# A change to a kernel

A Trainium2 kernel in raw Bass. Each change is traced through the code before it is run; then its result is given, and at the end why.

## The inputs

From the reference program:

~~~python
kernel_name = 'mk_seq_preln_d2_jaxref_r8_0d22b3'
~~~

The reference program's inputs, by name, type and shape:

~~~text
L0_attn_x: float32 [8, 512, 128]
L0_attn_Wq: float32 [128, 128]
L0_attn_Wk: float32 [128, 128]
L0_attn_Wv: float32 [128, 128]
L0_attn_Wbeta: float32 [128, 16]
L0_attn_Wg: float32 [128, 128]
L0_attn_Wout: float32 [128, 128]
L0_attn_ln_g: float32 [128]
L0_attn_ln_b: float32 [128]
L0_ffn_rw1: float32 [128, 512]
L0_ffn_rb1: float32 [512]
L0_ffn_rw2: float32 [512, 8]
L0_ffn_rb2: float32 [8]
L0_ffn_ew1: float32 [8, 128, 512]
L0_ffn_eb1: float32 [8, 512]
L0_ffn_ew2: float32 [8, 512, 128]
L0_ffn_eb2: float32 [8, 128]
L1_attn_ln_w: float32 [128]
L1_attn_ln_b: float32 [128]
L1_attn_Wq: float32 [128, 64]
L1_attn_Wk: float32 [128, 64]
L1_attn_Wv: float32 [128, 128]
L1_attn_gk_w1: float32 [128, 16]
L1_attn_gk_w2: float32 [16, 64]
L1_attn_gk_b2: float32 [64]
L1_attn_Wg: float32 [128, 128]
L1_attn_rms_w: float32 [8]
L1_attn_Wo: float32 [128, 128]
L1_attn_W1: float32 [128, 256]
L1_attn_b1: float32 [256]
L1_attn_W2: float32 [256, 128]
L1_attn_b2: float32 [128]
L1_ffn_router_w: float32 [128, 16]
L1_ffn_router_b: float32 [16]
L1_ffn_w1: float32 [16, 128, 256]
L1_ffn_b1: float32 [16, 256]
L1_ffn_w2: float32 [16, 256, 128]
L1_ffn_b2: float32 [16, 128]
~~~

## The kernel

This version passes the check below. Parts that the changes do not touch are left out, as marked.

~~~python
import concourse.bass as bass
from concourse import mybir
from contextlib import ExitStack
class Steps:
    def __init__(self, eng, sem):
        self.eng, self.sem, self.count = eng, sem, 0
    def done(self, ins):
        ins.then_inc(self.sem, 1)
        self.count += 1
        self.eng.wait_ge(self.sem, self.count)
class LoopSteps:
    def __init__(self, eng, sem, base, per_round):
        self.eng, self.sem, self.base, self.per_round, self.value = eng, sem, base, per_round, 0
    def round(self, r, earlier=0):
        self.value = r * self.per_round + (self.base + earlier)
    def done(self, ins):
        ins.then_inc(self.sem, 1)
        self.value = self.value + 1
        self.eng.wait_ge(self.sem, self.value)
def build(nc, I, out):
    f32, f16, i32, u32 = mybir.dt.float32, mybir.dt.float16, mybir.dt.int32, mybir.dt.uint32
# ... lines 22 to 24 left out
    MUL, ADD, SUB, MAX = ALU.mult, ALU.add, ALU.subtract, ALU.max
    B, T, C = I["L0_attn_x"].shape
    NT = T // 128
    TILES = B * NT
    H = 16
    D = C // H
    DK = 4
    E0, TOP0, CAP, HC0 = 8, 2, 512, 4
    ROWS = E0 * CAP
# ... lines 34 to 37 left out
    bts = bass.ts
    ctx = ExitStack()
    with ctx:
        def sb(name, shape, dt=f32):
            return ctx.enter_context(nc.sbuf_tensor(name, shape, dt))
        def sem(name):
            return ctx.enter_context(nc.semaphore(name))
        resid = sb("resid", [128, TILES, C])
        A = [sb(f"A{n}", [128, B * T]) for n in range(1, 8)]
        A1, A2, A3, A4, A5, A6, A7 = A
        scratch = sb("scratch", [128, 11 * 1024])
        def carve(k, n=1):
            return scratch[:, k * 1024:(k + n) * 1024]
        ident = sb("ident", [128, 128])
        ones = sb("ones", [128, 128])
        center = sb("center", [128, 128])
        ones16 = sb("ones16", [128, 128], f16)
        tri = sb("tri", [128, 128], f16)
        headsum = sb("headsum", [128, 240])
# ... lines 57 to 63 stand in the diff
        epsc = sb("epsc", [128, 1])
        rows = sb("rows", [76, 128])
        cols = sb("cols", [128, 76])
        brow = sb("brow", [1, 152])
        bcast = sb("bcast", [128, 152])
# ... lines 69 to 75 stand in the diff
        u_kq = sb("u_kq", [128, 2, 64])
        u_v, u_g, u_o = (sb(n, [128, 128]) for n in ("u_v", "u_g", "u_o"))
        u_gk1, u_gk2 = sb("u_gk1", [128, 16]), sb("u_gk2", [16, 64])
        u_1, u_2 = sb("u_1", [128, 256]), sb("u_2", [128, 2, C])
        u_r = sb("u_r", [128, E1])
        mb2 = sb("mb2", [E1, C])
        stats = sb("stats", [128, TILES, 6])
        mean = sb("mean", [128, TILES])
        var = sb("var", [128, TILES])
        rstd = sb("rstd", [128, TILES])
# ... lines 86 to 91 stand in the diff
        disp = nc.dram_tensor("disp", (ROWS, C), f32).ap()
        eo_rows = nc.dram_tensor("eo_rows", (ROWS, C), f32).ap()
        HEAD = 4
# ... lines 95 to 113 stand in the diff
                   "rms_mm", "rms_spread", "proj_o1", "tr11", "hid11_mm", "mlp_mm", "tr12", "lg12_mm"],
        }
        signals = {n: sem(n) for v in SIGNALS.values() for n in v}
        def S(name):
            return signals[name]
        def start_signals(eng, who):
            for n in SIGNALS[who]:
                eng.sem_inc(S(n), HEAD)
        s_x = [sem(f"x_loaded{k}") for k in range(2)]
        stage_done, s_w0, s_w, s_wm0, s_wm1, s_out = (
# ... lines 124 to 129 stand in the diff
        s_disp = [sem(f"disp_loaded{k}") for k in range(E0 // 2)]
        s_gathered = [sem(f"eo_gathered{u}") for u in range(2)]
        s_ln_high, s_log = sem("gate_ln_then_high"), sem("gate_log")
        s_routed = sem("layer1_routed")
        s_carried = sem("waits_carried")
        s_dve, s_links = sem("dve_steps"), sem("dve_loop_steps")
# ... lines 136 to 145 stand in the diff
            for b in range(2):
                body(b, b % 2, b == 0, False, 0)
            with eng.Fori(1, B // 2 - 1) as i:
                for u in range(2):
                    body(2 * i + u, u, False, False, i)
            for b in range(B - 2, B):
# ... lines 152 to 160 stand in the diff
        xd = A5[:, :].rearrange("p (n c) -> p n c", c=C)
        eo = A4[:, :].rearrange("p (n c) -> p n c", c=C)
        e0w1 = A6[:, :].rearrange("p (e h) -> p e h", e=E0)
        e0w2 = A7[:, :].rearrange("p (e i c) -> p e i c", e=E0, c=C)
        z = A1[:, :].rearrange("p (n c) -> p n c", c=C)
        v1, sg1 = A3, A4
        kq_hl = A2[:, :].bitcast(f16).rearrange("p (s n) -> p s n", s=2)
        gate = A5[:, 0:2048]
        gate_hl = A5[:, 2048:4096].bitcast(f16).rearrange("p (s n) -> p s n", s=2)
        o1 = A3
        x_hl = A2[:, :].bitcast(f16).rearrange("p (s n) -> p s n", s=2)
# ... lines 172 to 174 left out
        w2_hl = A4[:, :].bitcast(f16).rearrange("p (s n) -> p s n", s=2)
        xn = [carve(0)[:, u * 512:(u + 1) * 512].rearrange("p (n c) -> p n c", c=C) for u in range(2)]
        xT = [carve(1)[:, u * 512:(u + 1) * 512] for u in range(2)]
        def halves(k):
            return [carve(k)[:, u * 512:(u + 1) * 512] for u in range(2)]
        sgm = halves(2)
        def pair(k):
            return carve(k).rearrange("p (j t) -> p j t", j=2)
        cs = [pair(0), pair(1)]
        kk = [pair(2), pair(3)]
        decay = [pair(4), pair(5)]
# ... lines 186 to 191 stand in the diff
        sqk = halves(6)
        nrm = carve(7)
        rn = carve(8)
        hid = [carve(2 * u + 2, 2).rearrange("p (i t) -> p i t", i=4) for u in range(2)]
        cstage = carve(2)[:, 0:64].rearrange("p (n e) -> p n e", n=4)
        cT = carve(2)[0:16, 512:1024]
        g1s = carve(7)[0:16, 0:512]
        hT2 = halves(8)
        h_full = [carve(n) for n in range(2)]
        h_high = [carve(4 + n)[:, 0:512].bitcast(f16) for n in range(4)]
        h_low = [carve(4 + n)[:, 512:1024].bitcast(f16) for n in range(4)]
# ... lines 203 to 235 left out
        def _(sp):
# ... lines 237 to 275 left out
            load(u_2[:, :, :], I["L1_attn_W2"].rearrange("(i p) c -> p i c", p=128))
            load(u_r[:, :], I["L1_ffn_router_w"])
            load(mb2[:, :], I["L1_ffn_b2"])
            assert count == W_LOADS
# ... lines 280 to 286 stand in the diff
            dv, ev = (v.rearrange("(n p) c -> p n c", p=128) for v in (disp, eo_rows))
            for k in range(E0 // 2):
                sp.dma_start(xd[:, bts(k, 2 * NT), :], dv[:, bts(k, 2 * NT), :]).then_inc(s_disp[k], 16)
# ... lines 290 to 296 stand in the diff
            ov = out.rearrange("b (n p) c -> b p n c", p=128)
            for b in range(B):
                sp.wait_ge(S("m1_acc"), at((b + 1) * E1 - 1))
                sp.dma_start(ov[b], resid[:, b * NT:(b + 1) * NT, :]).then_inc(s_out, 16)
            sp.wait_ge(s_out, 16 * B)
        @block.gpsimd
        def _(pool):
            start_signals(pool, "pool")
            st = Steps(pool, s_pool)
            pool.memset(epsc[:, :], EPS)
            pool.memset(carve(10), 0.0)
            pool.memset(ident[:, :], 0.0)
            pool.memset(ones[:, :], 1.0)
            pool.memset(center[:, :], -1.0 / C)
            pool.memset(tri[:, :], 1.0)
            pool.memset(ones16[:, :], 1.0)
            pool.memset(headsum[:, :], 1.0)
# ... lines 314 to 320 stand in the diff
            sel(out=ident[:, :], in_=ident[:, :], compare_op=ALU.not_equal, fill=1.0, base=0,
                pattern=[[-1, 128]], channel_multiplier=1)
            sel(out=center[:, :], in_=center[:, :], compare_op=ALU.not_equal, fill=1.0 - 1.0 / C, base=0,
                pattern=[[-1, 128]], channel_multiplier=1)
            sel(out=tri[:, :], in_=tri[:, :], compare_op=ALU.is_gt, fill=0.0, base=0,
                pattern=[[1, 128]], channel_multiplier=-1)
            sel(out=headsum[:, :], in_=headsum[:, :], compare_op=ALU.is_ge, fill=0.0, base=112 * D,
                pattern=[[-D, 240]], channel_multiplier=1)
            sel(out=expand[:, :, :].rearrange("p b (h i) -> p b h i", i=D),
                in_=expand[:, :, :].rearrange("p b (h i) -> p b h i", i=D),
                compare_op=ALU.not_equal, fill=1.0, base=0, pattern=[[-H, B], [-1, H], [0, D]], channel_multiplier=1)
# ... lines 332 to 340 stand in the diff
                    compare_op=ALU.not_equal, fill=1.0, base=-64 * u, pattern=[[-1, DK], [-DK, H], [0, D]],
                    channel_multiplier=1)
            st.done(pool.tensor_copy(iota[:, :], iota_i[:, :]))
            sel(out=headsum[:, :], in_=headsum[:, :], compare_op=ALU.is_ge, fill=0.0, base=D - 1 - 112 * D,
# ... lines 345 to 358 stand in the diff
                    pool.tensor_tensor(prod[n % 2][:, 0, :], prod[n % 2][:, 0, :], prod[n % 2][:, 1, :],
                                       ADD).then_inc(S("r_pair"), 1)
                for b in range(B):
                    for p in range(pairs):
                        n = layer[0] + b * pairs + p
                        pool.wait_ge(S("r_coef"), at(n))
                        pool.wait_ge(S("r_scanned"), at(n, 2))
                        pool.tensor_tensor(cbuf[p % 2], cs[p % 2],
                                           v[:, bts(b, T)].unsqueeze(1).to_broadcast([128, 2, T]),
                                           MUL).then_inc(S("r_c"), 1)
# ... lines 369 to 376 stand in the diff
                pool.wait_ge(S("proj_o"), at(b, 2))
                pool.tensor_tensor(yg[u], y[u], sg0[:, bts(b, T)], MUL).then_inc(S("yg_ready"), 1)
            stage_end(pool, 4)
            pool.wait_ge(s_zeroed, 16 * (ROWS * C // (128 * 1024)))
            for b in range(B):
                pool.wait_ge(S("slots"), at(b))
                pool.wait_ge(S("xn5_kept"), at(b))
                for t in range(b * NT, (b + 1) * NT):
                    for k in range(TOP0):
                        pool.indirect_dma_start(out=disp[:, :], in_=xn5[:, t, :], in_offset=None,
                                                out_offset=bass.IndirectOffsetOnAxis(ap=slot_to[:, k, t:t + 1], axis=0),
                                                bounds_check=ROWS - 1, oob_is_err=False).then_inc(s_scattered, 16)
# ... lines 389 to 409 left out
            for b in range(B):
                xs, zs = resid[:, bts(b, NT), :], z[:, bts(b, NT), :]
                st.done(pool.tensor_tensor(xs, xs, zs, ADD))
                pool.tensor_tensor(xs, xs, bcast[:, 24:152].unsqueeze(1).to_broadcast([128, NT, C]),
                                   ADD).then_inc(S("x_b2"), 1)
# ... lines 415 to 418 left out
            for n in range(B * E1):
                pool.wait_ge(S("m1_high"), at(n))
                pool.wait_ge(S("m1_out_mm"), at(n, 4))
                pool.tensor_tensor(h_low[n % 4], h_full[n % 2], h_high[n % 4], SUB).then_inc(S("m1_low"), 1)
            pool.drain().then_inc(stage_done, 1)
        @block.scalar
        def _(act):
            A_ = nc.scalar.activation
            def norm_std(n):
                act.wait_ge(s_var, n + 1)
                A_(rstd[:, :], var[:, :], ACT.Sqrt, bias=epsc[:, 0:1]).then_inc(s_std, 1)
# ... lines 430 to 433 left out
            def xT_copy(b, u):
                act.wait_ge(S("tr1"), at(b))
                act.wait_ge(S("proj_v"), at(b, 2))
                A_(xT[u], bank(u), ACT.Copy).then_inc(S("xT1"), 1)
            def stage1(b, u, first, last, i):
                c = bts(b, T)
# ... lines 440 to 495 stand in the diff
                A_(o0[:, bts(b, T)], bank(b % 2), ACT.Copy)
                A_(sq[b % 2], bank(b % 2), ACT.Square).then_inc(S("o_sq"), 1)
            act.wait_ge(S("o_var"), at(B - 1))
            A_(nrm[0:B, 0:512], bank(2)[0:B, :], ACT.Sqrt, bias=epsc[0:B, 0:1]).then_inc(s_nrm, 1)
            norm_std(1)
            stage_end(act, 4)
            def xT5_copy(b, u):
                act.wait_ge(S("tr5"), at(b))
                A_(xT[u], bank(u), ACT.Copy).then_inc(S("xT5"), 1)
                act.wait_ge(S("xn5"), at(b))
                wait_apart(act)
                A_(xn5[:, bts(b, NT), :], xn[u], ACT.Copy).then_inc(S("xn5_kept"), 1)
            def router_hidden(b, u):
                act.wait_ge(S("lgT5_mm"), at(b, 2))
                for h in range(HC0):
                    act.wait_ge(S("hid5_mm"), at(b * HC0 + h))
                    A_(hid[u][:, h, :], bank(2 + h), ACT.Relu,
                       bias=cols[:, RB1 + h:RB1 + h + 1]).then_inc(S("hid5"), 1)
            def stage5(b, u, first, last, i):
# ... lines 515 to 518 left out
                A_(lg5_T, bank(6)[0:E0, :], ACT.Copy).then_inc(S("lg5_T"), 1)
# ... lines 520 to 531 left out
            def hidden0(e):
                act.wait_ge(S("m0_out_mm"), at(e, 2))
                for h in range(HC0):
                    n = e * HC0 + h
                    act.wait_ge(S("m0_hid_mm"), at(n))
                    A_(hid[e % 2][:, h, :], bank(2 + h), ACT.Relu,
                       bias=cols[:, EB1 + n:EB1 + n + 1]).then_inc(S("m0_hid"), 1)
# ... lines 539 to 549 left out
            def make_h(b, u):
# ... lines 551 to 553 left out
                for t in range(NT):
                    g = b * NT + t
                    last = A_(xn[u][:, t, :], z[:, g, :], ACT.Identity, scale=rstd[:, bass.ds(g, 1)],
                              bias=mean[:, bass.ds(g, 1)])
                last.then_inc(S("xn7"), 1)
            def hT_copy(b, u):
                act.wait_ge(S("tr7"), at(b))
                A_(xT[u], bank(u), ACT.Identity, scale=cols[:, LNW1:LNW1 + 1],
                   bias=cols[:, LNB1:LNB1 + 1]).then_inc(S("hT7"), 1)
            def stage7(b, u, first, last, i):
                half = slice(64 * u, 64 * u + 64)
# ... lines 565 to 580 left out
                A_(gate[half, bts(i, T)], bank(5)[half, :], ACT.Identity,
                   bias=cols[half, GKB:GKB + 1]).then_inc(S("gk_copied"), 1)
# ... lines 583 to 591 left out
            st = Steps(act, s_act)
# ... lines 593 to 622 left out
            def hT2_copy(b, u):
                act.wait_ge(S("tr11"), at(b))
                act.wait_ge(S("hid11_mm"), at(2 * b + 1, 4))
                A_(hT2[u], bank(u), ACT.Identity, scale=cols[:, LNW1:LNW1 + 1],
                   bias=cols[:, LNB1:LNB1 + 1]).then_inc(S("hT11"), 1)
            def stage11(b, u, first, last, i):
                act.wait_ge(S("mlp_mm"), at(b, 2))
                for h in range(2):
                    act.wait_ge(S("hid11_mm"), at(2 * b + h))
                    A_(hid[u][:, h, :], bank(2 + h), ACT.Gelu,
                       bias=cols[:, AB1 + h:AB1 + h + 1]).then_inc(S("hid11"), 1)
# ... lines 634 to 665 left out
            with act.Fori(0, B) as b:
                for e in range(E1):
                    n = b * E1 + e
                    act.wait_ge(S("m1_low"), at(n, 2))
                    for h in range(HC1):
                        act.wait_ge(S("m1_hid_mm"), at(n * HC1 + h))
                        A_(h_full[e % 2][:, h * T:(h + 1) * T], bank((e * HC1 + h) % 4), ACT.Gelu, scale=1.0 / SCALE,
                           bias=cols[:, MB1 + e * HC1 + h:MB1 + e * HC1 + h + 1]).then_inc(S("m1_hid"), 1)
# ... lines 674 to 682 left out
        def _(dve):
            V = nc.vector
            TT, TS, STT = V.tensor_tensor, V.tensor_scalar, V.scalar_tensor_tensor
# ... lines 686 to 689 left out
            def norm_scalars(st, n):
# ... lines 691 to 696 left out
                STT(out=var[:, :], in0=var[:, :], scalar=1.0 / C, in1=tmpb[:, :], op0=MUL, op1=ADD).then_inc(s_var, 1)
                dve.wait_ge(s_std, n + 1)
                st.done(V.reciprocal(rstd[:, :], rstd[:, :]))
            def normalise(dst, src, b):
                for t in range(NT):
                    g = b * NT + t
                    last = TS(dst(t), src[:, g, :], mean[:, bass.ds(g, 1)], rstd[:, bass.ds(g, 1)], SUB, MUL)
                return last
            start_signals(dve, "dve")
            st = Steps(dve, s_dve)
            for half in range(2):
                dve.wait_ge(s_x[half], 16 * (B // 2))
                with dve.Fori(half * (B // 4), (half + 1) * (B // 4)) as i:
                    for u in range(2):
                        tile_stats(resid, 2 * i + u).then_inc(S("stats"), 1)
            dve.wait_ge(S("stats"), at(B - 1))
# ... lines 713 to 720 stand in the diff
                normalise(lambda t: xn[u][:, t, :], src, b).then_inc(S(ready), 1)
            def stage1(b, u, first, last, i):
                c = bts(b, T)
                if there(b, 2):
                    xn_ahead(b + 2, u, resid, "tr1", "xn1")
# ... lines 726 to 763 stand in the diff
                for j in range(2):
                    last = V.tensor_tensor_scan(out=state[:, j, :], data0=decays[:, j, :], data1=cbuf[p % 2][:, j, :],
                                                initial=0.0, op0=MUL, op1=ADD)
                last.then_inc(S("r_scanned"), 1)
            def read_out(layer, n, p):
                dve.wait_ge(S("r_scanned"), at(n))
# ... lines 770 to 791 stand in the diff
                u = b % 2
                dve.wait_ge(S(proj), at(b))
                xs = dst[:, b * NT:(b + 1) * NT, :]
                TT(xs, xs, bank(5 + u).rearrange("p (n c) -> p n c", c=C), ADD).then_inc(S(added), 1)
                dve.wait_ge(S(added), at(b))
                tile_stats(dst, b).then_inc(S("stats"), 1)
            for b in range(B):
                u = b % 2
                dve.wait_ge(S("o_spread"), at(b))
                dve.wait_ge(S("yg_ready"), at(b, 2))
                TT(y[u], o0[:, bts(b, T)], bank(3 + u), MUL).then_inc(S("y_raw"), 1)
                dve.wait_ge(S("y_raw"), at(b))
                TS(y[u], y[u], cols[:, LNG:LNG + 1], cols[:, LNB:LNB + 1], MUL, ADD).then_inc(S("y_ready"), 1)
# ... lines 805 to 807 left out
            dve.wait_ge(S("stats"), at(2 * B - 1))
# ... lines 809 to 812 left out
            def route(b, u):
                links.round(b)
                dve.wait_ge(S("lg5_mm"), at(b))
                TT(lg5[u], bank(6)[:, 0:NT * E0].rearrange("p (n e) -> p n e", e=E0),
                   bcast[:, 0:E0].unsqueeze(1).to_broadcast([128, NT, E0]), ADD).then_inc(S("lg5_added"), 1)
# ... lines 818 to 973 left out
                tile_stats(resid, b).then_inc(S("stats"), 1)
# ... lines 975 to 1026 left out
            with dve.Fori(0, B) as b:
                for e in range(E1):
# ... lines 1029 to 1036 left out
                    if e == 6:
# ... lines 1038 to 1040 left out
                        TT(xs, xs, bank(7).rearrange("p (n c) -> p n c", c=C), ADD).then_inc(S("m1_bias"), 1)
                        dve.wait_ge(S("m1_bias"), at(b))
            dve.drain().then_inc(stage_done, 1)
        @block.tensor
        def _(pe):
            def mm(o, l, r, start=True, stop=True):
                return nc.tensor.matmul(o, l, r, start=start, stop=stop)
# ... lines 1048 to 1062 left out
                pe.wait_ge(S(ready), at(b))
                pe.wait_ge(S(copied), at(b, 2))
                transposes(bank(u), xn[u]).then_inc(S(done), 1)
            def stage1(b, u, first, last, i):
                if not last:
# ... lines 1068 to 1104 stand in the diff
                if p == 0:
# ... lines 1106 to 1142 stand in the diff
            variance(B - 1)
            pe.wait_ge(s_rn, 3)
            def project0(b):
                u = b % 2
                pe.wait_ge(S("yg_ready"), at(b))
                pe.wait_ge(S("x_added"), at(b, 2))
                tokens_out(bank(5 + u), yg[u], w_o[:, :]).then_inc(S("proj_o"), 1)
            for b in range(B):
                pe.wait_ge(S("y_raw"), at(b, 2))
                mm(bank(3 + b % 2), spread[:, b, :], rn[0:B, 0:512]).then_inc(S("o_spread"), 1)
# ... lines 1153 to 1167 left out
            def router_hidden(b, u):
                pe.wait_ge(S("xT5"), at(b))
                for h in range(HC0):
                    pe.wait_ge(S("hid5"), at(b * HC0 + h, HC0))
                    mm(bank(2 + h), tile(w_r1, h), xT[u]).then_inc(S("hid5_mm"), 1)
# ... lines 1173 to 1250 left out
            def recur1(b, half, u, first=False, last=False):
                P = DK // 2
                for p in range(P):
                    n = b * P + (LAYER1[0] + p)
                    pe.wait_ge(S("r_scanned"), at(n, 1))
                    picked_pair(2, lambda j: pickg[:, u, 2 * p + j, :], gate_hl, half).then_inc(S("r1_e"), 1)
# ... lines 1257 to 1260 left out
                    pe.wait_ge(S("r_prod"), at(n, 1))
                    picked_pair(4, lambda j: pickg[:, 1, 2 * p + j, :], kq_hl, b).then_inc(S("r_q"), 1)
# ... lines 1263 to 1267 left out
            recur1(0, 0, 0, first=True)
            recur1(1, 0, 1)
            with pe.Fori(1, B // 2 - 1) as i:
# ... lines 1271 to 1273 left out
            recur1(B - 1, B // 2 - 1, 1, last=True)
            sum_up(LAYER1, B - 1, DK // 2 - 1, 1, DK // 2)
            stage_end(pe, 9)
            for b in range(B):
                pe.wait_ge(S("o1_sq"), at(b))
                mm(bank(0), headsum[:, 112 - H * b:240 - H * b], sq[b % 2],
                   start=b == 0, stop=b == B - 1).then_inc(S("rms_mm"), 1)
            pe.wait_ge(s_rn, 4)
            def project1(b):
                u = b % 2
                pe.wait_ge(S("yg1_ready"), at(b))
                pe.wait_ge(S("z_added"), at(b, 2))
                tokens_out(bank(5 + u), yg[u], u_o[:, :]).then_inc(S("proj_o1"), 1)
            for b in range(B):
                pe.wait_ge(S("y1_raw"), at(b, 2))
                mm(bank(3 + b % 2), expand[:, b, :], rn[:, 0:512]).then_inc(S("rms_spread"), 1)
# ... lines 1290 to 1301 left out
            def stage11(b, u, first, last, i):
                pe.wait_ge(S("hT11"), at(b))
                for h in range(2):
                    pe.wait_ge(S("hid11"), at(2 * b + h, 2))
                    mm(bank(2 + h), tile(u_1, h), hT2[u]).then_inc(S("hid11_mm"), 1)
# ... lines 1307 to 1336 left out
            def outputs1(b, e):
# ... lines 1338 to 1340 left out
                for t in range(NT):
                    for k, (sh, sw) in enumerate(PARTS):
                        for h in range(HC1):
                            w = slice((e * HC1 + h) * 128, (e * HC1 + h) * 128 + 128)
                            part = (h_high, h_low)[sh][e % 4][:, h * T + t * 128:h * T + t * 128 + 128]
# ... lines 1346 to 1398 left out
~~~

## The check

Each version is built for the chip and then run in the instruction-level simulator with its race detector on. The run must end, and the outputs must be finite and agree with the reference within bounds. A version can fail by a data race, a semaphore race, a deadlock, NaN or inf, wrong values, a read of memory that it has not written, or a refusal by the build. The simulator fills memory that was never written with NaN and refuses most reads of bytes that still belong to an earlier tile.

## Change 1, to the kernel above

~~~diff
--- before.py
+++ after.py
@@ -57,7 +57,6 @@
         expand = sb("expand", [128, B, 128])
         meanrow = sb("meanrow", [128, 15])
         spread = sb("spread", [8, B, 128])
-        pick = sb("pick", [128, D, 128], f16)
         pickg = sb("pickg", [128, 2, DK, 128], f16)
         iota_i = sb("iota_i", [128, E1], i32)
         iota = sb("iota", [128, E1])
@@ -69,7 +68,6 @@
         LNG, LNB, RB1, EB1, LNW1, LNB1, AB1, MB1, GKB, RMSW = 0, 1, 2, 6, 38, 39, 40, 42, 74, 75
         w_q, w_k, w_v, w_g, w_o = (sb(n, [128, 128]) for n in ("w_q", "w_k", "w_v", "w_g", "w_o"))
         w_b = sb("w_b", [128, H])
-        w_brep = sb("w_brep", [128, 128])
         w_r1 = sb("w_r1", [128, 512])
         w_r2 = sb("w_r2", [128, HC0, E0])
         eb2 = sb("eb2", [E0, C])
@@ -86,6 +84,7 @@
         tmpa = sb("tmpa", [128, TILES])
         tmpb = sb("tmpb", [128, TILES])
         coef1 = sb("coef", [128, TILES, E1])
+        nr = sb("nr", [128, 3, T])
         PS = ctx.enter_context(nc.psum_tensor("PS", [128, 8, 512], f32))
         def bank(n, k=1):
             return PS[:, n, :] if k == 1 else PS[:, n:n + k, :]
@@ -95,19 +94,18 @@
         def at(n, k=0):
             return n + (HEAD + 1 - k)
         SIGNALS = {
-            "pool": ["bk_ready", "m1_low", "r_c", "r_pair", "yg_ready", "x_b2"],
-            "act": ["xT1", "q_copied", "k_copied", "beta", "sgm1", "sq_k", "q_high", "bk_high",
-                    "r_coef", "r0_decay", "r_o", "o_sq", "xT5", "hid5",
+            "pool": ["kk_pool", "r0_c", "m1_low", "r_c", "r_pair", "yg_ready", "x_b2"],
+            "act": ["xT1", "q_copied", "k_copied", "beta", "sgm1", "sq_head",
+                    "r0_decay", "r_coef", "r_o", "o_sq", "xT5", "hid5",
                     "xn5_kept", "lg5_T", "xdT", "m0_hid", "x_std", "m1_cs", "m1_cT", "m1_hid", "m1_high",
                     "xn7", "hT7", "kq_high", "v_copied7", "g1", "gk_copied", "sg_7", "o1_sq", "hT11", "hid11", "w_high",
                     "xs12", "x_high"],
-            "dve": ["stats", "xn1", "v_copied", "sg_1", "bk_in", "q_norm", "r0_kk", "r_scanned", "r_prod",
+            "dve": ["stats", "xn1", "v_copied", "sg_1", "bk_ready", "kk_dve", "r0_scanned", "r0_prod", "o_row", "r_scanned", "r_prod",
                     "y_raw", "y_ready", "x_added", "xn5", "lg5_added", "picked", "placed", "slots", "eo", "moe_added", "x_var",
                     "m1_bias", "m1_acc", "h_scalars", "kq_low",
                     "y1_raw", "yg1_ready", "z_added",
                     "xn11", "mlp_added", "xn12", "x_low", "lg12_added"],
-            "pe": ["tr1", "proj_q", "proj_k", "proj_b", "proj_g", "proj_v", "ss_k", "rk_mm", "rq_mm",
-                   "r0_bk", "r_q", "r_acc", "centred", "o_var", "o_spread", "proj_o",
+            "pe": ["tr1", "proj_q", "proj_k", "proj_b", "proj_g", "proj_v", "ss_head", "r0_acc", "r_q", "r_acc", "centred", "o_var", "o_spread", "proj_o",
                    "tr5", "hid5_mm", "lgT5_mm", "lg5_mm", "counts", "trd",
                    "m0_hid_mm", "m0_out_mm", "m1_cT_mm", "m1_hid_mm", "m1_out_mm", "m1_bias_mm",
                    "tr7", "kq_mm", "v_mm7", "g_mm7", "g1_mm", "gk_mm", "r1_k", "r1_e",
@@ -124,6 +122,8 @@
             sem(n) for n in ("stage_done", "w0_loaded", "w_loaded", "moe0_loaded", "moe1_loaded", "out_written"))
         s_const, s_colsT = sem("consts_ready"), sem("cols_transposed")
         s_nrm, s_rn = sem("norms"), sem("norm_reciprocals")
+        s_kin, s_bin, s_vqin = (sem(f"{n}_by_head") for n in ("k", "beta", "v_and_q"))
+        s_back = sem("o_by_token")
         s_diff, s_exp = sem("logits_less_largest"), sem("their_exp")
         s_eb2_mm, s_eb2 = sem("eb2_spread"), sem("eb2_copied")
         s_zeroed, s_scattered, s_eo = sem("disp_zeroed"), sem("tokens_scattered"), sem("eo_written")
@@ -136,10 +136,13 @@
         s_act = sem("act_steps8")
         s_pool = sem("pool_steps0")
         s_var, s_std = sem("token_variances"), sem("token_deviations")
-        LAYER0, LAYER1 = (0, 0), (B * D // 2, B)
+        LAYER1 = (0, 0)
+        STAGES = (0, 1, 3, 4, 5, 6, 7, 8, 9, 10, 11, 12)
+        def ended(k):
+            return 4 * (STAGES.index(k) + 1)
         def stage_end(eng, k):
             eng.drain().then_inc(stage_done, 1)
-            eng.wait_ge(stage_done, 4 * (k + 1))
+            eng.wait_ge(stage_done, ended(k))
         def wait_apart(eng):
             eng.sem_inc(s_carried, 1)
         def skewed(eng, body):
@@ -152,9 +155,12 @@
                 body(b, b % 2, False, b == B - 1, b // 2)
         def there(b, k):
             return not isinstance(b, int) or b + k < B
-        q0, k0, v0, sg0, bk0 = A1, A2, A3, A4, A5
-        q_hl = A6[:, :].bitcast(f16).rearrange("p (s n) -> p s n", s=2)
-        bk_hl = A7[:, :].bitcast(f16).rearrange("p (s n) -> p s n", s=2)
+        def by_row(v):
+            return v[:, :].rearrange("p (d t) -> p d t", t=T)
+        sg0 = A4
+        kR, qR, vR, bkR = by_row(A1), by_row(A2), by_row(A3), by_row(A5)
+        kS, qS = by_row(A6), by_row(A7)
+        beta = nr[:, 2, :]
         o0 = A1
         xn5 = A3[:, :].rearrange("p (n c) -> p n c", c=C)
         eb2_rep = A2[:, 0:E0 * C].rearrange("p (e c) -> p e c", c=C)
@@ -186,6 +192,26 @@
         cbuf = [pair(6), pair(7)]
         state = pair(8)
         prod = [pair(9), pair(10)]
+        vS, bS, qq = by_row(carve(3, 4)), by_row(carve(7, 4)), by_row(carve(3, 4))
+        c_ring = [pair(n) for n in range(3)]
+        p_ring = [pair(3), pair(4)]
+        kk_home = [by_row(A6)[:, 2 * n:2 * n + 2, :] for n in range(4)]
+        kk_home += [by_row(A7)[:, 2 * n:2 * n + 2, :] for n in range(4)]
+        kk_home += [pair(n) for n in (7, 8, 9, 10, 5, 6)]
+        HALF = D // 2
+        kk_at, kk_made, kk_reuse = {}, {}, {}
+        unused, emptied = list(range(len(kk_home))), {}
+        for i in range(D):
+            if i % 2 and i >= 3:
+                for a in range(i - 1):
+                    emptied[kk_at[a, (i - 3) // 2]] = (i - 1) * D - 1
+                    unused.append(kk_at[a, (i - 3) // 2])
+            for m in range(i // 2, HALF):
+                kk_at[i, m] = unused.pop(0)
+                kk_reuse[i, m] = emptied.get(kk_at[i, m])
+                kk_made[i, m] = sum(a > 0 for a, _ in kk_made) if i else m
+        def kk_pair(i, m):
+            return kk_home[kk_at[i, m]]
         y = halves(3)
         yg = halves(4)
         sq = halves(5)
@@ -280,7 +306,20 @@
             sp.wait_ge(s_const, 1)
             for k in range(ROWS * C // (128 * 1024)):
                 sp.dma_start(disp[bts(k, 1024), :].rearrange("(p r) c -> p (r c)", p=128), carve(10)).then_inc(s_zeroed, 16)
-            sp.wait_ge(stage_done, 4 * 4)
+            for b in range(B):
+                rows_b = slice(H * b, H * b + H)
+                sp.wait_ge(S("q_copied"), at(b))
+                sp.dma_start(qR[rows_b], qS[:, b, :]).then_inc(s_vqin, 16)
+                sp.wait_ge(S("k_copied"), at(b))
+                sp.dma_start(kR[rows_b], kS[:, b, :]).then_inc(s_kin, 16)
+                sp.wait_ge(S("beta"), at(b))
+                sp.dma_start(beta[rows_b, :], bS[0:H, b, :]).then_inc(s_bin, 16)
+                sp.wait_ge(S("v_copied"), at(b))
+                sp.dma_start(vR[rows_b], vS[:, b, :]).then_inc(s_vqin, 16)
+            sp.wait_ge(S("o_row"), at(D - 1))
+            for b in range(B):
+                sp.dma_start(o0[:, bts(b, T)], vR[H * b:H * b + H]).then_inc(s_back, 16)
+            sp.wait_ge(stage_done, ended(3))
             sp.dma_start(e0w1, I["L0_ffn_ew1"].rearrange("e c h -> c e h")).then_inc(s_wm0, 16)
             sp.dma_start(e0w2, I["L0_ffn_ew2"].rearrange("e (i p) c -> p e i c", p=128)).then_inc(s_wm0, 16)
             sp.wait_ge(s_scattered, 16 * TOP0 * TILES)
@@ -290,7 +329,7 @@
             for e in range(E0):
                 sp.wait_ge(S("eo"), at(e))
                 sp.dma_start(ev[:, bts(e, NT), :], eo[:, bts(e, NT), :]).then_inc(s_eo, 16)
-            sp.wait_ge(stage_done, 4 * 8)
+            sp.wait_ge(stage_done, ended(7))
             sp.dma_start(e1w1[:, :].rearrange("p (e h) -> p e h", e=E1), I["L1_ffn_w1"].rearrange("e c h -> c e h")).then_inc(s_wm1, 16)
             sp.dma_start(e1w2[:, :].rearrange("p (e i c) -> p e i c", e=E1, c=C),
                          I["L1_ffn_w2"].rearrange("e (i p) c -> p e i c", p=128)).then_inc(s_wm1, 16)
@@ -314,7 +353,6 @@
             pool.memset(expand[:, :, :], 0.0)
             pool.memset(meanrow[:, :], 0.0)
             pool.memset(spread[:, :, :], 0.0)
-            pool.memset(pick[:, :, :], 0.0)
             pool.iota(iota_i[:, :], pattern=[[1, E1]], base=0, channel_multiplier=0)
             st.done(pool.memset(pickg[:, :, :, :], 0.0))
             sel = pool.affine_select
@@ -332,9 +370,6 @@
             sel(out=spread[:, :, :], in_=spread[:, :, :], compare_op=ALU.not_equal, fill=1.0, base=0,
                 pattern=[[-1, B], [0, 128]], channel_multiplier=1)
             pool.memset(meanrow[:, 7:8], 1.0 / C)
-            sel(out=pick[:, :, :].rearrange("p j (h i) -> p j h i", i=D),
-                in_=pick[:, :, :].rearrange("p j (h i) -> p j h i", i=D),
-                compare_op=ALU.not_equal, fill=1.0, base=0, pattern=[[-1, D], [-D, H], [0, D]], channel_multiplier=1)
             for u in range(2):
                 sel(out=pickg[:, u, :, :].rearrange("p k (h i) -> p k h i", i=D),
                     in_=pickg[:, u, :, :].rearrange("p k (h i) -> p k h i", i=D),
@@ -345,14 +380,33 @@
                 pattern=[[D, 240]], channel_multiplier=-1).then_inc(s_const, 1)
             stage_end(pool, 0)
             stage_end(pool, 1)
-            for b in range(B):
-                c = bts(b, T)
-                pool.wait_ge(S("bk_in"), at(b))
-                pool.tensor_tensor(bk0[:, c], k0[:, c], bk0[:, c], MUL).then_inc(S("bk_ready"), 1)
-                pool.wait_ge(S("bk_high"), at(b))
-                pool.wait_ge(S("bk_ready"), at(b))
-                pool.tensor_tensor(bk_hl[:, 1, c], bk0[:, c], bk_hl[:, 0, c], SUB)
-            stage_end(pool, 2)
+            def decay_products(i, m):
+                j = max(i, 2 * m)
+                if kk_reuse[i, m] is not None:
+                    pool.wait_ge(S("r0_decay"), at(kk_reuse[i, m]))
+                pool.tensor_tensor(kk_pair(i, m)[:, j - 2 * m:2, :], kR[:, j:2 * m + 2, :],
+                                   bkR[:, i, :].unsqueeze(1).to_broadcast([128, 2 * m + 2 - j, T]),
+                                   MUL).then_inc(S("kk_pool"), 1)
+            def written(i, p):
+                n = i * HALF + p
+                if n >= 3:
+                    pool.wait_ge(S("r0_scanned"), at(2 * (n - 3) + 1))
+                pool.tensor_tensor(c_ring[n % 3], bkR[:, 2 * p:2 * p + 2, :],
+                                   vR[:, i, :].unsqueeze(1).to_broadcast([128, 2, T]), MUL).then_inc(S("r0_c"), 1)
+            pool.wait_ge(s_vqin, 16 * 2 * B)
+            pool.wait_ge(S("bk_ready"), at(0))
+            written(0, 0)
+            pool.wait_ge(S("bk_ready"), at(1))
+            for i in range(D):
+                for p in range(HALF):
+                    if (i, p) != (0, 0):
+                        written(i, p)
+                    if i < D - 1 and p % 2:
+                        ahead = list(range((i + 1) // 2, HALF))
+                        cut = (len(ahead) + 1) // 2
+                        for m in (ahead[:cut] if p == 1 else ahead[cut:]):
+                            decay_products(i + 1, m)
+            stage_end(pool, 3)
             def additions(layer, v, pairs):
                 def pair_sum(n):
                     pool.wait_ge(S("r_prod"), at(n))
@@ -369,8 +423,6 @@
                         if n > layer[0]:
                             pair_sum(n - 1)
                 pair_sum(layer[0] + B * pairs - 1)
-            additions(LAYER0, v0, D // 2)
-            stage_end(pool, 3)
             for b in range(B):
                 u = b % 2
                 pool.wait_ge(S("y_ready"), at(b))
@@ -440,56 +492,46 @@
                 if not last:
                     xT_copy(b + 1, 1 - u)
                 act.wait_ge(S("proj_q"), at(b))
-                A_(q0[:, c], bank(2), ACT.Copy).then_inc(S("q_copied"), 1)
+                A_(A7[:, c], bank(2), ACT.Copy).then_inc(S("q_copied"), 1)
                 act.wait_ge(S("proj_k"), at(b))
-                A_(k0[:, c], bank(3), ACT.Copy).then_inc(S("k_copied"), 1)
+                A_(A6[:, c], bank(3), ACT.Copy).then_inc(S("k_copied"), 1)
                 act.wait_ge(S("proj_b"), at(b))
-                A_(bk0[:, c], bank(6), ACT.Sigmoid).then_inc(S("beta"), 1)
+                if not there(b, 2):
+                    act.wait_ge(s_zeroed, 16 * (ROWS * C // (128 * 1024)))
+                A_(carve(7, 4)[0:H, c], bank(6)[0:H, :], ACT.Sigmoid).then_inc(S("beta"), 1)
                 act.wait_ge(S("proj_g"), at(b))
                 act.wait_ge(S("sg_1"), at(b, 2))
                 A_(sgm[u], bank(5), ACT.Sigmoid).then_inc(S("sgm1"), 1)
             xT_copy(0, 0)
             skewed(act, stage1)
             stage_end(act, 1)
-            for b in range(B):
-                act.wait_ge(S("ss_k"), at(b, 2))
-                A_(sq[b % 2], q0[:, bts(b, T)], ACT.Square)
-                A_(sqk[b % 2], k0[:, bts(b, T)], ACT.Square).then_inc(S("sq_k"), 1)
             act.wait_ge(s_colsT, 1)
             A_(cols[:, :], bank(6)[:, 0:76], ACT.Copy)
             A_(bcast[:, :], bank(7)[:, 0:152], ACT.Copy)
-            act.wait_ge(S("ss_k"), at(B - 1))
-            A_(nrm[:, 0:512], bank(0), ACT.Sqrt).then_inc(s_nrm, 1)
-            A_(nrm[:, 512:1024], bank(1), ACT.Sqrt).then_inc(s_nrm, 1)
-            for b in range(B):
-                c = bts(b, T)
-                act.wait_ge(S("q_norm"), at(b))
-                A_(q_hl[:, 0, c], q0[:, c], ACT.Copy).then_inc(S("q_high"), 1)
-                act.wait_ge(S("bk_ready"), at(b))
-                A_(bk_hl[:, 0, c], bk0[:, c], ACT.Copy).then_inc(S("bk_high"), 1)
-            stage_end(act, 2)
+            def squares(src, dst, part):
+                for d in part:
+                    A_(dst[:, d, :], src[:, d, :], ACT.Square).then_inc(S("sq_head"), 1)
+            act.wait_ge(s_kin, 16 * B)
+            squares(kR, bkR, range(D))
+            act.wait_ge(s_vqin, 16 * 2 * B)
+            squares(qR, qq, range(HALF))
+            act.wait_ge(S("ss_head"), at(0))
+            A_(nr[:, 0, :], bank(4), ACT.Sqrt).then_inc(s_nrm, 1)
+            squares(qR, qq, range(HALF, D))
+            act.wait_ge(S("ss_head"), at(1))
+            A_(nr[:, 1, :], bank(5), ACT.Sqrt).then_inc(s_nrm, 1)
+            for i in range(D):
+                for j in range(D):
+                    n = i * D + j
+                    a, m = min(i, j), max(i, j) // 2
+                    act.wait_ge(S("kk_pool" if a else "kk_dve"), at(kk_made[a, m]))
+                    if n >= 2:
+                        act.wait_ge(S("r0_scanned"), at(n - 2))
+                    A_(bank(n % 2), kk_pair(a, m)[:, max(i, j) % 2, :], ACT.Identity, scale=-1.0, bias=1.0).then_inc(S("r0_decay"), 1)
+            stage_end(act, 3)
             def outputs(layer, dst, b, u, pairs):
                 act.wait_ge(S("r_acc"), at(b * pairs + (layer[0] + pairs - 1)))
                 A_(dst[:, bts(b, T)], bank(6 + u), ACT.Copy).then_inc(S("r_o"), 1)
-            def decays(b, u, first):
-                for p in range(D // 2):
-                    n = b * (D // 2) + p
-                    act.wait_ge(S("r0_bk"), at(n))
-                    act.wait_ge(S("r_c"), at(n, 2))
-                    act.wait_ge(S("r0_kk"), at(n, 2))
-                    A_(cs[p % 2], bank(2 * (p % 2), 2), ACT.Copy).then_inc(S("r_coef"), 1)
-                    act.wait_ge(S("r0_kk"), at(n))
-                    act.wait_ge(S("r_scanned"), at(n, 2))
-                    A_(decay[p % 2], kk[p % 2], ACT.Identity, scale=-1.0, bias=1.0).then_inc(S("r0_decay"), 1)
-                    if p == 2 and not first:
-                        outputs(LAYER0, o0, b - 1, 1 - u, D // 2)
-            decays(0, 0, True)
-            decays(1, 1, False)
-            with act.Fori(1, B // 2) as i:
-                for u in range(2):
-                    decays(2 * i + u, u, False)
-            outputs(LAYER0, o0, B - 1, 1, D // 2)
-            stage_end(act, 3)
             for b in range(B):
                 act.wait_ge(S("centred"), at(b))
                 act.wait_ge(S("o_var"), at(b, 2))
@@ -713,8 +755,6 @@
             dve.wait_ge(s_const, 1)
             norm_scalars(st, 0)
             dve.wait_ge(s_w0, 16 * W0_LOADS)
-            V.tensor_copy(w_brep[:, :].rearrange("p (h i) -> p h i", i=D),
-                          w_b[:, :].unsqueeze(2).to_broadcast([128, H, D]))
             stage_end(dve, 0)
             def xn_ahead(b, u, src, transposed, ready):
                 dve.wait_ge(S(transposed), at(b, 2))
@@ -726,38 +766,60 @@
                 dve.wait_ge(S("sgm1"), at(b))
                 TT(sg0[:, c], bank(5), sgm[u], MUL).then_inc(S("sg_1"), 1)
                 dve.wait_ge(S("proj_v"), at(b))
-                V.tensor_copy(v0[:, c], bank(4)).then_inc(S("v_copied"), 1)
+                V.tensor_copy(carve(3, 4)[:, c], bank(4)).then_inc(S("v_copied"), 1)
             xn_ahead(0, 0, resid, "tr1", "xn1")
             xn_ahead(1, 1, resid, "tr1", "xn1")
             skewed(dve, stage1)
             stage_end(dve, 1)
-            def q_low(b):
-                c = bts(b, T)
-                dve.wait_ge(S("q_high"), at(b))
-                TT(q_hl[:, 1, c], q0[:, c], q_hl[:, 0, c], SUB)
             dve.wait_ge(s_w, 16 * W_LOADS)
             TS(u_kq[:, 1, :], u_kq[:, 1, :], float(DK) ** -0.5, None, MUL)
-            for s in range(2):
+            def inverse_norm(s):
                 dve.wait_ge(s_nrm, s + 1)
-                half = slice(512 * s, 512 * s + 512)
-                st.done(TS(nrm[:, half], nrm[:, half], 1e-12, None, MAX))
-                V.reciprocal(rn[:, half], nrm[:, half]).then_inc(s_rn, 1)
-            for b in range(B):
-                c = bts(b, T)
-                dve.wait_ge(S("rk_mm"), at(b))
-                TT(k0[:, c], k0[:, c], bank(4 + b % 2), MUL).then_inc(S("bk_in"), 1)
-                dve.wait_ge(S("rq_mm"), at(b))
-                TT(q0[:, c], q0[:, c], bank(2 + b % 2), MUL).then_inc(S("q_norm"), 1)
-                if b:
-                    q_low(b - 1)
-            q_low(B - 1)
-            stage_end(dve, 2)
-            def beta_kk(b, p):
-                n = b * (D // 2) + p
-                dve.wait_ge(S("r_coef"), at(n))
-                dve.wait_ge(S("r0_decay"), at(n, 2))
-                TT(kk[p % 2], cs[p % 2], k0[:, bts(b, T)].unsqueeze(1).to_broadcast([128, 2, T]),
-                   MUL).then_inc(S("r0_kk"), 1)
+                st.done(TS(nr[:, s, :], nr[:, s, :], 1e-12, None, MAX))
+                st.done(V.reciprocal(nr[:, s, :], nr[:, s, :]))
+            def over_rows(v, n):
+                return v.unsqueeze(1).to_broadcast([128, n, T])
+            def first_products(m):
+                TT(kk_pair(0, m), kR[:, 2 * m:2 * m + 2, :], over_rows(bkR[:, 0, :], 2),
+                   MUL).then_inc(S("kk_dve"), 1)
+            inverse_norm(0)
+            st.done(TT(kR, kR, over_rows(nr[:, 0, :], D), MUL))
+            dve.wait_ge(s_bin, 16 * B)
+            TT(bkR[:, 0:2, :], kR[:, 0:2, :], over_rows(beta, 2), MUL).then_inc(S("bk_ready"), 1)
+            dve.wait_ge(S("bk_ready"), at(0))
+            first_products(0)
+            TT(bkR[:, 2:D, :], kR[:, 2:D, :], over_rows(beta, D - 2), MUL).then_inc(S("bk_ready"), 1)
+            for m in range(1, HALF):
+                first_products(m)
+            inverse_norm(1)
+            def scanned(i, p):
+                n = i * HALF + p
+                dve.wait_ge(S("r0_c"), at(n))
+                if n >= 2:
+                    dve.wait_ge(S("r0_prod"), at(n - 2))
+                for u in range(2):
+                    dve.wait_ge(S("r0_decay"), at(2 * n + u))
+                    V.tensor_tensor_scan(out=bank(2 + 2 * (n % 2) + u), data0=bank(u), data1=c_ring[n % 3][:, u, :],
+                                         initial=0.0, op0=MUL, op1=ADD).then_inc(S("r0_scanned"), 1)
+            def read(n):
+                dve.wait_ge(S("r0_scanned"), at(2 * n + 1))
+                if n >= 2:
+                    dve.wait_ge(S("r0_acc"), at(n - 2))
+                p = n % HALF
+                TT(p_ring[n % 2], bank(2 + 2 * (n % 2), 2), qR[:, 2 * p:2 * p + 2, :], MUL).then_inc(S("r0_prod"), 1)
+            def row_out(i):
+                dve.wait_ge(S("r0_acc"), at(i * HALF + HALF - 1))
+                TT(vR[:, i, :], bank(6 + i % 2), nr[:, 1, :], MUL).then_inc(S("o_row"), 1)
+            for i in range(D):
+                for p in range(HALF):
+                    scanned(i, p)
+                    if i or p:
+                        read(i * HALF + p - 1)
+                    if i and p == 1:
+                        row_out(i - 1)
+            read(D * HALF - 1)
+            row_out(D - 1)
+            stage_end(dve, 3)
             def scan(layer, n, p, decays):
                 dve.wait_ge(S("r_c"), at(n))
                 dve.wait_ge(S("r_prod"), at(n, 1))
@@ -770,22 +832,6 @@
                 dve.wait_ge(S("r_q"), at(n))
                 dve.wait_ge(S("r_acc"), at(n, 2))
                 TT(prod[p % 2], bank(4, 2), state, MUL).then_inc(S("r_prod"), 1)
-            def recur0(b, last):
-                for p in range(D // 2):
-                    n = b * (D // 2) + p
-                    if p < D // 2 - 1:
-                        beta_kk(b, p + 1)
-                    elif not last:
-                        beta_kk(b + 1, 0)
-                    dve.wait_ge(S("r0_decay"), at(n))
-                    scan(LAYER0, n, p, decay[p % 2])
-                    read_out(LAYER0, n, p)
-            dve.wait_ge(s_zeroed, 16 * (ROWS * C // (128 * 1024)))
-            beta_kk(0, 0)
-            with dve.Fori(0, B - 1) as b:
-                recur0(b, False)
-            recur0(B - 1, True)
-            stage_end(dve, 3)
             dve.wait_ge(s_nrm, 3)
             V.reciprocal(rn[0:B, 0:512], nrm[0:B, 0:512]).then_inc(s_rn, 1)
             def add_projection(b, dst, proj, added):
@@ -1068,37 +1114,39 @@
                     transpose_ahead(b + 1, 1 - u, "xn1", "xT1", "tr1")
                 pe.wait_ge(S("xT1"), at(b))
                 for n, w, free, done in ((2, w_q, "q_copied", "proj_q"), (3, w_k, "k_copied", "proj_k"),
-                                         (6, w_brep, "beta", "proj_b"), (5, w_g, "sg_1", "proj_g"),
+                                         (6, w_b, "beta", "proj_b"), (5, w_g, "sg_1", "proj_g"),
                                          (4, w_v, "v_copied", "proj_v")):
                     pe.wait_ge(S(free), at(b, 1))
-                    mm(bank(n), w[:, :], xT[u]).then_inc(S(done), 1)
+                    mm(bank(n)[0:H, :] if w is w_b else bank(n), w[:, :], xT[u]).then_inc(S(done), 1)
             transpose_ahead(0, 0, "xn1", "xT1", "tr1")
             skewed(pe, stage1)
             stage_end(pe, 1)
             pe.wait_ge(s_w, 16 * W_LOADS)
             nc.tensor.transpose(bank(6)[:, 0:76], rows[:, :], ident[0:76, 0:76])
             mm(bank(7)[:, 0:152], ones[0:1, :], brow[:, :]).then_inc(s_colsT, 1)
-            for b in range(B):
-                window = headsum[:, 112 - H * b:240 - H * b]
-                pe.wait_ge(S("sq_k"), at(b))
-                mm(bank(0), window, sq[b % 2], start=b == 0, stop=b == B - 1)
-                mm(bank(1), window, sqk[b % 2], start=b == 0, stop=b == B - 1).then_inc(S("ss_k"), 1)
-            pe.wait_ge(s_rn, 2)
-            for b in range(B):
-                pe.wait_ge(S("bk_in"), at(b, 2))
-                mm(bank(4 + b % 2), expand[:, b, :], rn[:, 512:1024]).then_inc(S("rk_mm"), 1)
-                pe.wait_ge(S("q_norm"), at(b, 2))
-                mm(bank(2 + b % 2), expand[:, b, :], rn[:, 0:512]).then_inc(S("rq_mm"), 1)
-            stage_end(pe, 2)
+            def square_sums(dst, src, earlier):
+                for d in range(D):
+                    pe.wait_ge(S("sq_head"), at(earlier + d))
+                    last = mm(bank(dst), ident[:, :], src[:, d, :], start=d == 0, stop=d == D - 1)
+                last.then_inc(S("ss_head"), 1)
+            square_sums(4, bkR, 0)
+            square_sums(5, qq, D)
+            for i in range(D):
+                for p in range(HALF):
+                    n = i * HALF + p
+                    pe.wait_ge(S("r0_prod"), at(n))
+                    if p == 0 and i >= 2:
+                        pe.wait_ge(S("o_row"), at(i - 2))
+                    for u in range(2):
+                        last = mm(bank(6 + i % 2), ident[:, :], p_ring[n % 2][:, u, :],
+                                  start=p == 0 and u == 0, stop=p == HALF - 1 and u == 1)
+                    last.then_inc(S("r0_acc"), 1)
+            stage_end(pe, 3)
             def picked_pair(dst, weights, src, b):
                 for j in range(2):
                     for s in range(2):
                         last = mm(bank(dst + j), weights(j), src[:, s, bts(b, T)], start=s == 0, stop=s == 1)
                 return last
-            def beta_k(b, p):
-                n = b * (D // 2) + p
-                pe.wait_ge(S("r_coef"), at(n, 2))
-                picked_pair(2 * (p % 2), lambda j: pick[:, 2 * p + j, :], bk_hl, b).then_inc(S("r0_bk"), 1)
             def sum_up(layer, b, p, u, pairs):
                 n = b * pairs + (layer[0] + p)
                 pe.wait_ge(S("r_pair"), at(n))
@@ -1106,37 +1154,13 @@
                     pe.wait_ge(S("r_o"), at(b + layer[1], 2))
                 mm(bank(6 + u), ident[:, :], prod[p % 2][:, 0, :], start=p == 0,
                    stop=p == pairs - 1).then_inc(S("r_acc"), 1)
-            def recur0(b, u, first=False, last=False):
-                P = D // 2
-                for p in range(P):
-                    n = b * P + p
-                    pe.wait_ge(S("r_prod"), at(n, 1))
-                    picked_pair(4, lambda j: pick[:, 2 * p + j, :], q_hl, b).then_inc(S("r_q"), 1)
-                    if p < P - 2:
-                        beta_k(b, p + 2)
-                    elif not last:
-                        beta_k(b + 1, p + 2 - P)
-                    if p:
-                        sum_up(LAYER0, b, p - 1, u, P)
-                    elif not first:
-                        sum_up(LAYER0, b - 1, P - 1, 1 - u, P)
-            beta_k(0, 0)
-            beta_k(0, 1)
-            recur0(0, 0, first=True)
-            recur0(1, 1)
-            with pe.Fori(1, B // 2 - 1) as i:
-                for u in range(2):
-                    recur0(2 * i + u, u)
-            recur0(B - 2, 0)
-            recur0(B - 1, 1, last=True)
-            sum_up(LAYER0, B - 1, D // 2 - 1, 1, D // 2)
-            stage_end(pe, 3)
             def variance(b):
                 pe.wait_ge(S("o_sq"), at(b))
                 mm(bank(2)[0:B, :], meanrow[:, 7 - b:15 - b], sq[b % 2],
                    start=b == 0, stop=b == B - 1).then_inc(S("o_var"), 1)
             for b in range(B):
                 pe.wait_ge(S("o_sq"), at(b, 2))
+                pe.wait_ge(s_back, 16 * B)
                 mm(bank(b % 2), center[:, :], o0[:, bts(b, T)]).then_inc(S("centred"), 1)
                 if b:
                     variance(b - 1)
~~~

### Trace

1. The hunks, in order.
- `pick` and `w_brep` are dropped; `nr` [128,3,T] is added.
- SIGNALS: `bk_ready` moves to dve; new are `kk_pool`, `r0_c`, `sq_head`, `kk_dve`, `r0_scanned`, `r0_prod`, `o_row`, `ss_head`, `r0_acc`.
- New semaphores `s_kin`, `s_bin`, `s_vqin`, `s_back`.
- `LAYER1 = (0, 0)`; stage 2 is removed; `ended(k)` gives the barrier count.
- Views kR=A1, qR=A2, vR=A3, bkR=A5, kS=A6, qS=A7, beta=`nr[:,2]`.
- Scratch views vS/qq=carve 3-6, bS=carve 7-10, `c_ring`, `p_ring`, 14 `kk_home` slots.
- SP: regrouping DMAs in and back; barrier waits use `ended`.
- Pool: `pick` setup goes; `written` and `decay_products` replace stage 2 and the layer-0 additions.
- Act: stage-1 destinations change; squares, Sqrt from banks 4/5, decays into banks 0/1.
- DVE: `inverse_norm` replaces the old norm loop; scans into banks 2-5; `row_out` from banks 6/7.
- PE: `w_b` projection, `square_sums`, accumulation in banks 6/7, a wait on `s_back`.

2. Sizes. `A5[:, 2048:4096]` and 512-wide banks give T=512, B=8; C=128, D=8, HALF=4, TILES=32. `bcast[:, 24:152]` with E0=8 gives E1=16. `at(n)` = n+5.

3. Does SBUF still fit? Bytes per partition: resid 16384, A 114688, scratch 45056 (176128); ident/ones/center 1536, ones16/tri 512, headsum 960, expand 4096, meanrow 60, spread 4096, pickg 2048, iotas 128, epsc 4 (189568); rows 512, cols 304, brow 608, bcast 608, five w 2560, w_b 64, w_r1 2048, w_r2 128, eb2 512 (196912); u tensors 4480, mb2 512, stats 768, five scalars 640, coef 2048 (205360); nr 6144. The total is 211504. The Trainium skill, "SBUF — State Buffer", leaves about 208 KiB usable, 212992 bytes. About 1.4 KiB remain before any padding.

4. Stage-1 writes. The sigmoid for b=6,7 lands in columns 3072-4095 of `carve(7, 4)`, which is carve(10), the source of the zeroing DMAs. `not there(b, 2)` holds for exactly b=6,7 and waits `s_zeroed`; SP issues those DMAs before its new loop. Each regrouping DMA waits for `at(b)` of its producer. Consumers wait full counts: `s_kin` 128, `s_bin` 128, `s_vqin` 256. The two sides are [16,8,512] and [128,512], with element order h·8+d on both; `dma_start`'s shape rule is not printed.

5. Overwriting staging memory.
- qq over vS: act waits `s_vqin, 16 * 2 * B` first.
- bkR squares, then DVE's bkR: `sq_head` → `ss_head` 5 → Sqrt → `s_nrm` 1 → `inverse_norm(0)`.
- A6 homes: the same chain starts after act's `s_kin` wait.
- A7 homes and carve 7-10 homes: pool waits `s_vqin`, and `bk_ready`, which follows `dve.wait_ge(s_bin, 16 * B)`.
- `p_ring` (carve 3, 4) is first written after `inverse_norm(1)`, so after `ss_head` 6.

6. `kk_home` by hand. i=0 takes 0-3, i=1 takes 4-7, i=2 takes 8-10. At i=3 homes 0 and 4 are freed with mark 15, and i=3 takes 11, 12, 13. i=4 takes 0, 4. At i=5 homes 1, 5, 8, 11 are freed with mark 31; i=5 takes 1, 5, i=6 takes 8, i=7 takes 11. The last readers are n=9 for m=0 and n=27 for m=1, both under their marks. Homes 12, 13 overlay qq: they are written in pool row 2, after `written(2,0)` waits `r0_scanned` at(11), and DVE scans only after `s_nrm` 2. Can the mark-31 wait block? Decay 31 needs scan 29, which needs `r0_c` n=14, issued in pool row 3, before the wait in row 4. `kk_made` counts in (i,m) order, which is the order pool emits.

7. PSUM in the recurrence. Decay 2n+u goes to bank u, after `r0_scanned` at(n-2) frees it. Each scan has one PSUM tensor input (`data0`), and so do `read` and `row_out`; all PSUM writes are fp32. n=0 writes banks 2,3; n=1 writes 4,5 after both Sqrt increments; n=2 waits `r0_prod` at(0); n=31 waits at(29). PE row i waits `o_row` at(i-2), which DVE emits at (i-1, p=1). Act's copies out of banks 6/7 carry no increment and their stage-2 drain is gone; PE's first write there follows increments of later act instructions, and the Trainium skill, "PSUM — Partial Sum Buffer", calls that queue strict FIFO. This is a possible weak spot, not a shown fault.

8. Values. Decay is 1−βk_ik_j, symmetric in i and j; the input is βk_j·v_i; the output is Σ_j state·q_j, scaled by 1/|q| in `row_out`. That equals the removed code's formula. `row_out(i)` overwrites `vR[:, i]` after `r0_acc` → `r0_prod` → `r0_scanned` → `r0_c`. The DMA back into A1 waits `o_row` at(7), downstream of `kk_pool` for (7,3), the last kR reader.

9. Barriers. `ended(1)`=8, `ended(3)`=12, `ended(7)`=28. All four engines drop stage 2 and keep stage 3, so the counts agree.

10. Increments that left with removed blocks. `s_nrm` still gets two Sqrt increments, so `dve.wait_ge(s_nrm, 3)` is met by the stage-4 Sqrt. `s_rn` differs. The removed loop ran `V.reciprocal(rn[:, half], nrm[:, half]).then_inc(s_rn, 1)` for s=0,1, giving 2. The kept `V.reciprocal(rn[0:B, 0:512], nrm[0:B, 0:512]).then_inc(s_rn, 1)` made it 3. That matches the old waits of 2, then 3, then 4, so no other increment came before stage 4. The replacement is `st.done(V.reciprocal(nr[:, s, :], nr[:, s, :]))`, which increments `s_dve` only.

11. Is the waiter changed? The last hunk ends at `variance(b - 1)`. The next printed lines, `variance(B - 1)` and `pe.wait_ge(s_rn, 3)`, are untouched. In stage 4: PE centres all eight batches after `s_back` 128, `o_var` reaches at(7), act's Sqrt brings `s_nrm` to 3, and DVE's reciprocal brings `s_rn` to 1. PE needs 3. DVE then stops at `dve.wait_ge(S("o_spread"), at(b))` for b=0, and `o_spread` is incremented only by a matmul behind PE's wait. Pool stops on `y_ready`; act stops in `norm_std(1)` on `s_var` 2. The one later increment belongs to layer 1, behind these waits, and would give only 2. The later `pe.wait_ge(s_rn, 4)` is short by two as well.

12. Weighing. The space total fits narrowly, and the stage-3 accesses are ordered by printed waits, with the banks 6/7 handover of step 7 as a possible concern only. The `s_rn` shortfall holds on every schedule: PE waits for 3 while the count stays at 1. The run should get through stage 3 and then hang in stage 4 at `pe.wait_ge(s_rn, 3)`.

Verdict before the run: it deadlocks (chance of passing: 2 in 100).

### Result

The version deadlocked.

~~~text
DeadlockException: Deadlock detected!
simulate(): machine quiescent with 6 timeline(s) still parked — deadlock:
  Core 0: PE waits for DVE, DVE waits for PE.
  The program has branches, so an instruction said to be still to come may never run.
  Core 0: PE is stuck at I-7089 (EventSemaphore, just before kernel.py:1093): norm_reciprocals (Sem228) is 1 and must be >= 3. DVE I-5400 (Reciprocal, kernel.py:999) would add 1, but comes 691 instructions after I-3817, where DVE is stuck.
  Core 0: DVE is stuck at I-3817 (EventSemaphore, just before kernel.py:848): o_spread (Sem187) is 4 and must be >= 5. PE I-7090 (Matmult, kernel.py:1093) would add 1, but comes 1 instruction after I-7089, where PE is stuck; 7 more instructions would add to it.
  Core 0: PL is stuck at I-356 (EventSemaphore, just before kernel.py:430): y_ready (Sem153) is 4 and must be >= 5. DVE I-3820 (TensorScalarPtr, kernel.py:850) would add 1, but comes 2 instructions after I-3817, where DVE is stuck; 7 more instructions would add to it.
  Core 0: ACT is stuck at I-1737 (Activation, kernel.py:481): token_variances (Sem254) is 1 and must be >= 2. DVE I-3920 (TensorScalarPtr, kernel.py:739) would add 1, but comes 69 instructions after I-3817, where DVE is stuck; 2 more instructions would add to it.
  Core 0: SP is stuck at I-176 (DMACopy, kernel.py:328): tokens_scattered (Sem238) is 0 and must be >= 1024. PL I-386 (DMACopy, kernel.py:438) would add 16, but comes 20 instructions after I-356, where PL is stuck; 63 more instructions would add to it.
~~~

## Trying a fix

Steps 10 and 11 found this: `norm_reciprocals` is `s_rn`, 1 where PE needs 3, and DVE's `o_spread` wait (4 of 5) closes the cycle. The two removed increments have no reader left, so the repair lowers both later waits by two, `pe.wait_ge(s_rn, 4)` included, rather than inventing increments.

~~~diff
--- before.py
+++ after.py
@@ -1166,5 +1166,5 @@
                     variance(b - 1)
             variance(B - 1)
-            pe.wait_ge(s_rn, 3)
+            pe.wait_ge(s_rn, 1)
             def project0(b):
                 u = b % 2
@@ -1303,5 +1303,5 @@
                 mm(bank(0), headsum[:, 112 - H * b:240 - H * b], sq[b % 2],
                    start=b == 0, stop=b == B - 1).then_inc(S("rms_mm"), 1)
-            pe.wait_ge(s_rn, 4)
+            pe.wait_ge(s_rn, 2)
             def project1(b):
                 u = b % 2
~~~

The stage-4 reciprocal is now the first increment of `s_rn`, and the one layer-1 reciprocal named in the message is the second, behind barriers, so waits of 1 and 2 count exactly what their matmuls read. No memory or other count changes. The risk is what the hang hid: the layer-1 recurrence with `LAYER1 = (0, 0)`, left-out lines that may assume old counts, and the output values, none of which has yet run. Chance of passing: 85 in 100.

The patched version passed the check.

The run confirms both counts of `s_rn`, for both layers; it was the simulator, and the patched version was not run on a chip. The patch cures the fault, adds no ordering and takes back no part of the change. The two hunks were run only together. That the second reciprocal belongs to layer 1 and lies behind barriers rests partly on left-out lines.

## Why change 1 failed

The rule comes from the code: a `wait_ge` on `s_rn` uses an absolute count, so it depends on every earlier increment. Before the change, `V.reciprocal(rn[:, half], nrm[:, half]).then_inc(s_rn, 1)` ran twice and so supplied two of the three increments that the stage-4 wait counts and two of the four that the layer-1 wait counts; the change removed both and left the waits as they were.

A chip would hang too: the Trainium skill, "Debugging Trainium Hangs", lists unsatisfiable semaphore waits as a cause of hangs.

The trace in hindsight. Steps 10 and 11 decided it, and they hold.

Step 11's "one later increment" rested on left-out lines; the message confirms one more. Step 2 inferred T, B and E1 rather than reading them. Step 7 mixes two counters in its first sentence on decays: with n the pair, decay 2n+u waits for `r0_scanned` at(2n+u-2); in the code's `at(n - 2)`, n counts the decays. The runs settle that SBUF still fits (the kernel built; step 3's 211504 of 212992 bytes counts only the printed allocations) and step 4's doubt over DMA shapes. The banks 6/7 handover of step 7 stands unchanged in the patched version and drew no race report in the simulator; on a chip it is not run.

To carry over. When a block is removed or rewritten in a kernel with hand-counted semaphores, list each `then_inc` that leaves or comes with it and recount every later absolute `wait_ge` on that semaphore, including waits outside the diff.
